# Retimed schedule of the embedding-duo transposes and the MLP steps across batch tiles (DUO_ROUNDS and MLP_ROUNDS)

A Trainium2 kernel in raw Bass, reviewed for correctness before it was run.

## The reference

~~~python
import numpy as np
import jax
import jax.numpy as jnp
def _softmax(x, axis=-1):
    return jax.nn.softmax(x, axis=axis)
def _gelu(x):
    return jax.nn.gelu(x, approximate=True)
def _silu(x):
    return jax.nn.silu(x)
def _sigmoid(x):
    return jax.nn.sigmoid(x)
def _layernorm(x, axis=-1, eps=1e-05):
    m = jnp.mean(x, axis=axis, keepdims=True)
    v = jnp.var(x, axis=axis, keepdims=True)
    return (x - m) / jnp.sqrt(v + eps)
def _scatter_add(tgt, idx, src, axis=0):
    return tgt.at[idx].add(src)
def _segment_sum(src, seg, n):
    return jax.ops.segment_sum(src, seg, n)
kernel_name = 'mk_dlrm_tower_d1_rec_r8_a99a77'
def setup_inputs(seed: int=0):
    np.random.seed(seed)
    _w = jnp.asarray
    def _rec_inputs():
        import jax
        import jax.numpy as jnp
        _tk = jax.random.key(seed)
        dense_ctx = jax.random.normal(jax.random.fold_in(_tk, 190), (2048, 16), jnp.float32)
        ids = jnp.stack([jax.random.randint(jax.random.fold_in(_tk, 200 + f), (2048,), 0, v, jnp.int32) for f, v in enumerate([125000, 1000, 1000, 1000, 12500, 1250, 12500, 1250, 1250, 1000, 1000, 125000, 12500, 125000, 12500, 1000, 1000, 12500, 12500, 12500, 1250, 12500, 1000, 1000, 1250, 1000, 1000, 1000, 1250, 1250, 1250, 1000])], axis=1)
        tbl_0 = 0.05 * jax.random.normal(jax.random.fold_in(_tk, 500 + 0), (125000, 64), jnp.float32)
        tbl_1 = 0.05 * jax.random.normal(jax.random.fold_in(_tk, 500 + 1), (1000, 64), jnp.float32)
        tbl_2 = 0.05 * jax.random.normal(jax.random.fold_in(_tk, 500 + 2), (1000, 64), jnp.float32)
        tbl_3 = 0.05 * jax.random.normal(jax.random.fold_in(_tk, 500 + 3), (1000, 64), jnp.float32)
        tbl_4 = 0.05 * jax.random.normal(jax.random.fold_in(_tk, 500 + 4), (12500, 64), jnp.float32)
        tbl_5 = 0.05 * jax.random.normal(jax.random.fold_in(_tk, 500 + 5), (1250, 64), jnp.float32)
        tbl_6 = 0.05 * jax.random.normal(jax.random.fold_in(_tk, 500 + 6), (12500, 64), jnp.float32)
        tbl_7 = 0.05 * jax.random.normal(jax.random.fold_in(_tk, 500 + 7), (1250, 64), jnp.float32)
        tbl_8 = 0.05 * jax.random.normal(jax.random.fold_in(_tk, 500 + 8), (1250, 64), jnp.float32)
        tbl_9 = 0.05 * jax.random.normal(jax.random.fold_in(_tk, 500 + 9), (1000, 64), jnp.float32)
        tbl_10 = 0.05 * jax.random.normal(jax.random.fold_in(_tk, 500 + 10), (1000, 64), jnp.float32)
        tbl_11 = 0.05 * jax.random.normal(jax.random.fold_in(_tk, 500 + 11), (125000, 64), jnp.float32)
        tbl_12 = 0.05 * jax.random.normal(jax.random.fold_in(_tk, 500 + 12), (12500, 64), jnp.float32)
        tbl_13 = 0.05 * jax.random.normal(jax.random.fold_in(_tk, 500 + 13), (125000, 64), jnp.float32)
        tbl_14 = 0.05 * jax.random.normal(jax.random.fold_in(_tk, 500 + 14), (12500, 64), jnp.float32)
        tbl_15 = 0.05 * jax.random.normal(jax.random.fold_in(_tk, 500 + 15), (1000, 64), jnp.float32)
        tbl_16 = 0.05 * jax.random.normal(jax.random.fold_in(_tk, 500 + 16), (1000, 64), jnp.float32)
        tbl_17 = 0.05 * jax.random.normal(jax.random.fold_in(_tk, 500 + 17), (12500, 64), jnp.float32)
        tbl_18 = 0.05 * jax.random.normal(jax.random.fold_in(_tk, 500 + 18), (12500, 64), jnp.float32)
        tbl_19 = 0.05 * jax.random.normal(jax.random.fold_in(_tk, 500 + 19), (12500, 64), jnp.float32)
        tbl_20 = 0.05 * jax.random.normal(jax.random.fold_in(_tk, 500 + 20), (1250, 64), jnp.float32)
        tbl_21 = 0.05 * jax.random.normal(jax.random.fold_in(_tk, 500 + 21), (12500, 64), jnp.float32)
        tbl_22 = 0.05 * jax.random.normal(jax.random.fold_in(_tk, 500 + 22), (1000, 64), jnp.float32)
        tbl_23 = 0.05 * jax.random.normal(jax.random.fold_in(_tk, 500 + 23), (1000, 64), jnp.float32)
        tbl_24 = 0.05 * jax.random.normal(jax.random.fold_in(_tk, 500 + 24), (1250, 64), jnp.float32)
        tbl_25 = 0.05 * jax.random.normal(jax.random.fold_in(_tk, 500 + 25), (1000, 64), jnp.float32)
        tbl_26 = 0.05 * jax.random.normal(jax.random.fold_in(_tk, 500 + 26), (1000, 64), jnp.float32)
        tbl_27 = 0.05 * jax.random.normal(jax.random.fold_in(_tk, 500 + 27), (1000, 64), jnp.float32)
        tbl_28 = 0.05 * jax.random.normal(jax.random.fold_in(_tk, 500 + 28), (1250, 64), jnp.float32)
        tbl_29 = 0.05 * jax.random.normal(jax.random.fold_in(_tk, 500 + 29), (1250, 64), jnp.float32)
        tbl_30 = 0.05 * jax.random.normal(jax.random.fold_in(_tk, 500 + 30), (1250, 64), jnp.float32)
        tbl_31 = 0.05 * jax.random.normal(jax.random.fold_in(_tk, 500 + 31), (1000, 64), jnp.float32)
        _rk = jax.random.fold_in(_tk, 7)
        W_top1 = 0.0441942 * jax.random.normal(jax.random.fold_in(_tk, 801), (512, 512), jnp.float32)
        W_top2 = 0.0441942 * jax.random.normal(jax.random.fold_in(_tk, 802), (512, 256), jnp.float32)
        W_top3 = 0.0625 * jax.random.normal(jax.random.fold_in(_tk, 803), (256, 1), jnp.float32)
        b_top1 = jnp.zeros((512,), jnp.float32)
        b_top2 = jnp.zeros((256,), jnp.float32)
        return (dense_ctx, ids, tbl_0, tbl_1, tbl_2, tbl_3, tbl_4, tbl_5, tbl_6, tbl_7, tbl_8, tbl_9, tbl_10, tbl_11, tbl_12, tbl_13, tbl_14, tbl_15, tbl_16, tbl_17, tbl_18, tbl_19, tbl_20, tbl_21, tbl_22, tbl_23, tbl_24, tbl_25, tbl_26, tbl_27, tbl_28, tbl_29, tbl_30, tbl_31, W_top1, b_top1, W_top2, b_top2, W_top3)
    dense_ctx, ids, tbl_0, tbl_1, tbl_2, tbl_3, tbl_4, tbl_5, tbl_6, tbl_7, tbl_8, tbl_9, tbl_10, tbl_11, tbl_12, tbl_13, tbl_14, tbl_15, tbl_16, tbl_17, tbl_18, tbl_19, tbl_20, tbl_21, tbl_22, tbl_23, tbl_24, tbl_25, tbl_26, tbl_27, tbl_28, tbl_29, tbl_30, tbl_31, W_top1, b_top1, W_top2, b_top2, W_top3 = _rec_inputs()
    def _L0_rec_setup():
        import jax, jax.numpy as jnp
        import numpy as np
        FIELDS = 32
        EMBED = 64
        BATCH = 1024
        PAIR = FIELDS * (FIELDS - 1) // 2
        def _pair_ids(fields):
            pairs = np.array([(i, j) for i in range(fields - 1) for j in range(i + 1, fields)], dtype=np.int32)
            return (jnp.asarray(pairs[:, 0]), jnp.asarray(pairs[:, 1]))
        key = jax.random.key(seed)
        k1, k2 = jax.random.split(key)
        inputs = jax.random.normal(k1, (BATCH, FIELDS, EMBED), dtype=jnp.float32)
        w = 0.05 * jax.random.normal(k2, (PAIR, EMBED, EMBED), dtype=jnp.float32)
        return {'inputs': inputs, 'w': w}
    _L0_rec_all = _L0_rec_setup()
    _L0_rec_in = {k: v for k, v in _L0_rec_all.items() if k in ('w',)}
    del _L0_rec_all
    return {'dense_ctx': dense_ctx, 'ids': ids, 'tbl_0': tbl_0, 'tbl_1': tbl_1, 'tbl_2': tbl_2, 'tbl_3': tbl_3, 'tbl_4': tbl_4, 'tbl_5': tbl_5, 'tbl_6': tbl_6, 'tbl_7': tbl_7, 'tbl_8': tbl_8, 'tbl_9': tbl_9, 'tbl_10': tbl_10, 'tbl_11': tbl_11, 'tbl_12': tbl_12, 'tbl_13': tbl_13, 'tbl_14': tbl_14, 'tbl_15': tbl_15, 'tbl_16': tbl_16, 'tbl_17': tbl_17, 'tbl_18': tbl_18, 'tbl_19': tbl_19, 'tbl_20': tbl_20, 'tbl_21': tbl_21, 'tbl_22': tbl_22, 'tbl_23': tbl_23, 'tbl_24': tbl_24, 'tbl_25': tbl_25, 'tbl_26': tbl_26, 'tbl_27': tbl_27, 'tbl_28': tbl_28, 'tbl_29': tbl_29, 'tbl_30': tbl_30, 'tbl_31': tbl_31, 'W_top1': W_top1, 'b_top1': b_top1, 'W_top2': W_top2, 'b_top2': b_top2, 'W_top3': W_top3, 'L0_rec_w': _L0_rec_in['w']}
def reference(dense_ctx, ids, tbl_0, tbl_1, tbl_2, tbl_3, tbl_4, tbl_5, tbl_6, tbl_7, tbl_8, tbl_9, tbl_10, tbl_11, tbl_12, tbl_13, tbl_14, tbl_15, tbl_16, tbl_17, tbl_18, tbl_19, tbl_20, tbl_21, tbl_22, tbl_23, tbl_24, tbl_25, tbl_26, tbl_27, tbl_28, tbl_29, tbl_30, tbl_31, W_top1, b_top1, W_top2, b_top2, W_top3, L0_rec_w):
    import jax
    import jax.numpy as jnp
    def _L0_rec_ref(inputs, w):
        import jax, jax.numpy as jnp
        import numpy as np
        FIELDS = 32
        EMBED = 64
        BATCH = 1024
        PAIR = FIELDS * (FIELDS - 1) // 2
        def _pair_ids(fields):
            pairs = np.array([(i, j) for i in range(fields - 1) for j in range(i + 1, fields)], dtype=np.int32)
            return (jnp.asarray(pairs[:, 0]), jnp.asarray(pairs[:, 1]))
        ids_x, ids_y = _pair_ids(FIELDS)
        p = inputs[:, ids_x, :]
        q = inputs[:, ids_y, :]
        pw = jnp.einsum('bpi,pij->bpj', p, w)
        out = jnp.einsum('bpj,bpj->bp', pw, q)
        return out
    e = jnp.stack([tbl_0[ids[:, 0]], tbl_1[ids[:, 1]], tbl_2[ids[:, 2]], tbl_3[ids[:, 3]], tbl_4[ids[:, 4]], tbl_5[ids[:, 5]], tbl_6[ids[:, 6]], tbl_7[ids[:, 7]], tbl_8[ids[:, 8]], tbl_9[ids[:, 9]], tbl_10[ids[:, 10]], tbl_11[ids[:, 11]], tbl_12[ids[:, 12]], tbl_13[ids[:, 13]], tbl_14[ids[:, 14]], tbl_15[ids[:, 15]], tbl_16[ids[:, 16]], tbl_17[ids[:, 17]], tbl_18[ids[:, 18]], tbl_19[ids[:, 19]], tbl_20[ids[:, 20]], tbl_21[ids[:, 21]], tbl_22[ids[:, 22]], tbl_23[ids[:, 23]], tbl_24[ids[:, 24]], tbl_25[ids[:, 25]], tbl_26[ids[:, 26]], tbl_27[ids[:, 27]], tbl_28[ids[:, 28]], tbl_29[ids[:, 29]], tbl_30[ids[:, 30]], tbl_31[ids[:, 31]]], axis=1)
    z = _L0_rec_ref(e, L0_rec_w)
    z = z.reshape(z.shape[0], -1)
    h = jnp.concatenate([z, dense_ctx], axis=1)
    h = jnp.maximum(h @ W_top1 + b_top1, 0.0)
    h = jnp.maximum(h @ W_top2 + b_top2, 0.0)
    y = h @ W_top3
    return y
_drawn_inputs = setup_inputs
def setup_inputs(seed=0):
    import zlib
    import numpy as np
    out = dict(_drawn_inputs(seed))
    spreads = {'b_top1': (0.0, 0.1), 'b_top2': (0.0, 0.1)}
    factors = {'tbl_0': 6.305,
     'tbl_1': 5.962,
     'tbl_2': 5.844,
     'tbl_3': 5.538,
     'tbl_4': 4.872,
     'tbl_5': 6.279,
     'tbl_6': 5.496,
     'tbl_7': 4.922,
     'tbl_8': 5.735,
     'tbl_9': 5.592,
     'tbl_10': 5.69,
     'tbl_11': 5.374,
     'tbl_12': 5.344,
     'tbl_13': 5.157,
     'tbl_14': 5.902,
     'tbl_15': 5.59,
     'tbl_16': 5.172,
     'tbl_17': 5.959,
     'tbl_18': 5.068,
     'tbl_19': 5.357,
     'tbl_20': 5.117,
     'tbl_21': 5.738,
     'tbl_22': 5.961,
     'tbl_23': 5.823,
     'tbl_24': 5.973,
     'tbl_25': 5.197,
     'tbl_26': 5.745,
     'tbl_27': 5.66,
     'tbl_28': 5.843,
     'tbl_29': 5.661,
     'tbl_30': 5.509,
     'tbl_31': 6.114}
    for name, (base, spread) in spreads.items():
        noise = np.random.default_rng([zlib.crc32(name.encode()), seed]).standard_normal(out[name].shape)
        drawn = base * np.exp(spread * noise) if base else spread * noise
        out[name] = jnp.asarray(drawn.astype(out[name].dtype))
    for name, factor in factors.items():
        out[name] = (out[name] * factor).astype(out[name].dtype)
    return out
~~~

## The kernel before

This version passed the check below.

~~~python
from contextlib import ExitStack
import concourse.bass as bass
from concourse import mybir
BATCH, FIELDS, EMBED, CTX = 2048, 32, 64, 16
HID1, HID2 = 512, 256
P = 128
TILE = 512
TILES = BATCH // TILE
SUBS = TILE // P
DUOS = FIELDS // 2
PAIRS = FIELDS * (FIELDS - 1) // 2
KTILES = 4
MLP_STEPS = HID1 // P + HID2 // P + 1
GATHERS = 16 * 2 * SUBS
def pair_index(i, j):
    return i * (FIELDS - 1) - i * (i - 1) // 2 + j - i - 1
def order_units():
    units = [(m, q) for m in range(DUOS - 2, 0, -1) for q in range(DUOS - 1, m, -1)]
    units += [(m, m) for m in range(DUOS - 2, -1, -2)]
    return units + [(0, q) for q in range(DUOS - 1, 0, -1)]
UNITS = order_units()
NUNIT = len(UNITS)
FIRST_OF_DUO = [min(u for u, mq in enumerate(UNITS) if m in mq or (mq[0] == mq[1] == m - 1)) for m in range(DUOS)]
FINAL_OF_DUO = [max(u for u, mq in enumerate(UNITS) if m in mq or (mq[0] == mq[1] == m - 1)) for m in range(DUOS)]
ROUND = 4
ROUNDS = NUNIT // ROUND
ROUNDS_KT = ROUNDS // KTILES
W_PARTS = [(a, min(a + 16, NUNIT)) for a in (0, 1, 3, 6, 10, 15, 21)] + [(a, a + 20) for a in (28, 48, 68, 88, 108)]
W_PARTS = [(a, b) for (a, _), (b, _) in zip(W_PARTS, W_PARTS[1:] + [(NUNIT, 0)])]
MAIN = 3
P_SLOTS = 8
LAG = 4
E_SLOTS = 24
G_SLOTS = 8
def z_row(u, x, upper):
    kt, c = divmod(2 * u + x, 64)
    s, g = divmod(c, 4)
    return kt * P + 32 * g + 2 * s + upper
def w1_rows():
    rows, ctx = [0] * (KTILES * P), 0
    for u, (m, q) in enumerate(UNITS):
        for x in range(2):
            for upper in range(2):
                if m != q:
                    rows[z_row(u, x, upper)] = pair_index(2 * m + x, 2 * q + upper)
                elif upper != x:
                    k = m + 1 - x
                    rows[z_row(u, x, upper)] = pair_index(2 * k, 2 * k + 1)
                else:
                    rows[z_row(u, x, upper)] = PAIRS + ctx
                    ctx += 1
    return rows
DUO_ROUNDS = (-4, -3, -2, -1, 0, 1, 2, 5, 7, 9, 11, 13, 16, 19, 22, 25)
MLP_ROUNDS = (3, 4, 6, 8, 10, 12, 14)
def order_events():
    due = {}
    for t in range(TILES):
        for j, r in enumerate(DUO_ROUNDS):
            m = DUOS - 1 - j
            at = t * NUNIT + ROUND * r if t else FIRST_OF_DUO[m] - (j > 6)
            due.setdefault(at, []).append(("duo", t, m))
        if t:
            for n, r in enumerate(MLP_ROUNDS):
                due.setdefault(t * NUNIT + ROUND * r, []).append(("mlp", t - 1, n))
    ev = []
    for t in range(TILES):
        for u in range(NUNIT):
            ev += due.get(t * NUNIT + u, [])
            ev.append(("unit", t, u))
            if u % ROUND == LAG - 1:
                r = t * ROUNDS + u // ROUND - 1
                if r >= 0:
                    ev.append(("reduce", r // ROUNDS, r % ROUNDS))
                    if r % ROUNDS_KT == ROUNDS_KT - 1:
                        ev.append(("z", r // ROUNDS, r % ROUNDS // ROUNDS_KT))
    ev += [("reduce", TILES - 1, ROUNDS - 1), ("z", TILES - 1, KTILES - 1)]
    return ev + [("mlp", TILES - 1, n) for n in range(MLP_STEPS)]
EVENTS = order_events()
EVICTED = {}
for _e in EVENTS:
    if _e[0] in ("duo", "mlp"):
        EVICTED[_e] = len(EVICTED) + 1
def dlrm_tower(nc, const, ids, wsrc, w1, w2, w3, b1, b2, ctx_t, tables, out):
    F32, I32 = mybir.dt.float32, mybir.dt.int32
    ALU, ACT = mybir.AluOpType, mybir.ActivationFunctionType
    LOW, UP = slice(0, EMBED), slice(EMBED, P)
    with ExitStack() as stack:
        def sb(name, shape, dt=F32):
            return stack.enter_context(nc.sbuf_tensor(name, shape, dt))
        def sem(name):
            return stack.enter_context(nc.semaphore(name))
        const_sb = sb("const_sb", [P, const.shape[1]])
        ident = const_sb[:, 0:P]
        sel = const_sb[:, P:P + 62]
        ctx_sel = const_sb[0:CTX, P + 62:].rearrange("p (g n) -> p g n", n=32)
        idx = sb("idx", [P, TILES, FIELDS * SUBS], I32)
        emb = sb("emb", [P, G_SLOTS, SUBS, P])
        e_t = sb("e_t", [P, E_SLOTS, TILE])
        w_sb = sb("w_sb", [P, NUNIT, P])
        prod = sb("prod", [P, 2 * P_SLOTS, TILE])
        ctx_y = sb("ctx_y", [33, BATCH])
        ctx_sb, y_sb = ctx_y[0:CTX, :], ctx_y[32:33, :]
        z_sb = sb("z_sb", [P, KTILES, TILE])
        h1 = sb("h1", [P, HID1 // P, TILE])
        h2 = sb("h2", [P, HID2 // P, TILE])
        w1_sb = sb("w1_sb", [P, KTILES, HID1])
        w2_sb = sb("w2_sb", [P, HID1 // P, HID2])
        w3_sb = sb("w3_sb", [P, HID2 // P])
        b1_sb = sb("b1_sb", [P, HID1 // P])
        b2_sb = sb("b2_sb", [P, HID2 // P])
        main_ps = stack.enter_context(nc.psum_tensor("main_ps", [P, 2 * MAIN, TILE], F32))
        z_ps = stack.enter_context(nc.psum_tensor("z_ps", [P, TILE], F32))
        x_ps = stack.enter_context(nc.psum_tensor("x_ps", [P, TILE], F32))
        const_in = sem("const_in")
        mlp_in = sem("mlp_in")
        ctx_in = sem("ctx_in")
        idx_in = [sem("idx_first"), sem("idx_rest")]
        w_in = [sem(f"w_in{k}") for k in range(len(W_PARTS))]
        gathered = [sem(f"gathered{s}") for s in range(G_SLOTS)]
        transposed = sem("transposed")
        evicted = sem("evicted")
        mains = sem("mains")
        products = sem("products")
        reduced = sem("reduced")
        z_out = sem("z_out")
        mlp_ps = sem("mlp_ps")
        y_out = sem("y_out")
        block = stack.enter_context(nc.Block())
        def duo_number(t, m):
            return DUOS * t + DUOS - 1 - m
        def e_duo(t, m, n=1):
            s = duo_number(t, m) % E_SLOTS
            return e_t[:, s:s + n, :]
        def mlp_bank(t, n):
            return main_ps[:, n, :] if t == TILES - 1 and n < 2 * MAIN else x_ps[:, :]
        @block.gpsimd
        def _(pool):
            pool.wait_ge(idx_in[0], 16)
            pool.nop(nofuse=True)
            for t in range(TILES):
                if t == 1:
                    pool.wait_ge(idx_in[1], 16)
                    pool.nop(nofuse=True)
                for m in range(DUOS - 1, -1, -1):
                    n = duo_number(t, m)
                    if n >= G_SLOTS:
                        pool.wait_ge(transposed, n - G_SLOTS + 1)
                        pool.nop(nofuse=True)
                    for odd in range(2):
                        f = 2 * m + odd
                        for s in range(SUBS):
                            pool.indirect_dma_start(
                                out=emb[:, n % G_SLOTS, s, odd * EMBED:(odd + 1) * EMBED], out_offset=None,
                                in_=tables[f], in_offset=bass.IndirectOffsetOnAxis(
                                    ap=idx[:, t, f * SUBS + s:f * SUBS + s + 1], axis=0),
                            ).then_inc(gathered[n % G_SLOTS], 16)
            for s in range(G_SLOTS):
                pool.wait_ge(gathered[s], GATHERS * (TILES * DUOS // G_SLOTS))
        @block.sync
        def _(sp):
            sp.dma_start(idx[:, 0, :], ids[:, 0, :]).then_inc(idx_in[0], 16)
            sp.dma_start(const_sb[:, :], const).then_inc(const_in, 16)
            for k, (a, b) in enumerate(W_PARTS):
                sp.dma_start(w_sb[:, a:b, :], wsrc[:, a:b, :]).then_inc(w_in[k], 16)
                if k == 6:
                    sp.dma_start(idx[:, 1:, :], ids[:, 1:, :]).then_inc(idx_in[1], 16)
                    sp.dma_start(ctx_sb[:, :], ctx_t).then_inc(ctx_in, 16)
            for dst, src in ((w1_sb, w1), (w2_sb, w2)):
                sp.dma_start(dst[:, :, :], src).then_inc(mlp_in, 16)
            for dst, src in ((w3_sb, w3), (b1_sb, b1), (b2_sb, b2)):
                sp.dma_start(dst[:, :], src).then_inc(mlp_in, 16)
            sp.wait_ge(evicted, EVICTED["mlp", TILES - 1, MLP_STEPS - 1])
            sp.dma_start(out, y_sb[:, :]).then_inc(y_out, 16)
            sp.wait_ge(y_out, 16)
        @block.tensor
        def _(pe):
            def transpose_duo(t, m):
                n = duo_number(t, m)
                pe.wait_ge(gathered[n % G_SLOTS], GATHERS * (n // G_SLOTS + 1))
                before = EVICTED["duo", t, m] - 1
                if before:
                    pe.wait_ge(evicted, before)
                for s in range(SUBS):
                    last = nc.tensor.transpose(x_ps[:, s * P:(s + 1) * P], emb[:, n % G_SLOTS, s, :], ident)
                last.then_inc(transposed, 1)
            def main_products(t, u):
                m, q = UNITS[u]
                for d in range(DUOS):
                    if FIRST_OF_DUO[d] == u:
                        pe.wait_ge(evicted, EVICTED["duo", t, d])
                for k, (a, _) in enumerate(W_PARTS):
                    if t == 0 and u == a:
                        pe.wait_ge(w_in[k], 16)
                done = NUNIT * t + u - MAIN + 1
                if done > 0:
                    pe.wait_ge(products, done)
                slot = 2 * ((NUNIT * t + u) % MAIN)
                even, odd = (e_duo(t, m + 1), e_duo(t, m)) if m == q else (e_duo(t, m), e_duo(t, m))
                nc.tensor.matmul(main_ps[:, slot, :], w_sb[LOW, u, :], even[LOW, 0, :], start=True, stop=True)
                nc.tensor.matmul(main_ps[:, slot + 1, :], w_sb[UP, u, :], odd[UP, 0, :], start=True, stop=True)\
                  .then_inc(mains, 1)
            def reduce_round(t, r):
                kt = r // ROUNDS_KT
                if r % ROUNDS_KT == 0 and KTILES * t + kt > 0:
                    pe.wait_ge(z_out, KTILES * t + kt)
                pe.wait_ge(products, NUNIT * t + ROUND * (r + 1))
                if r == ROUNDS - 1 and t == 0:
                    pe.wait_ge(ctx_in, 16)
                for k in range(2 * ROUND):
                    c = 2 * ROUND * (r % ROUNDS_KT) + k
                    s, g = divmod(c, 4)
                    last = nc.tensor.matmul(z_ps[32 * g:32 * g + 32, :], sel[:, 30 - 2 * s:62 - 2 * s],
                                            prod[:, (2 * (NUNIT * t + ROUND * r) + k) % (2 * P_SLOTS), :], start=(s == 0), stop=(s == 15 and r < ROUNDS - 1))
                if r == ROUNDS - 1:
                    for g in range(4):
                        last = nc.tensor.matmul(z_ps[32 * g:32 * g + 32, :], ctx_sel[:, g, :],
                                                ctx_sb[:, t * TILE:(t + 1) * TILE], start=False, stop=True)
                last.then_inc(reduced, 1)
            def mlp(t, n):
                bank = mlp_bank(t, n)
                if t == 0 and n == 0:
                    pe.wait_ge(mlp_in, 5 * 16)
                pe.wait_ge(evicted, EVICTED["mlp", t, 0] - 1 if t == TILES - 1 and n else EVICTED["mlp", t, n] - 1)
                if t == TILES - 1:
                    pe.wait_ge(products, NUNIT * TILES)
                if n < HID1 // P:
                    w, x, m = w1_sb, z_sb, n
                elif n < MLP_STEPS - 1:
                    w, x, m = w2_sb, h1, n - HID1 // P
                else:
                    w, x, m = w3_sb, h2, 0
                depth = HID2 // P if x is h2 else KTILES
                for k in range(depth):
                    if n == 0 and k in (0, KTILES - 1):
                        pe.wait_ge(z_out, KTILES * (t + 1) - (k == 0))
                    if n == HID1 // P:
                        pe.wait_ge(evicted, EVICTED["mlp", t, k])
                    if x is h2:
                        pe.wait_ge(evicted, EVICTED["mlp", t, HID1 // P + k])
                        lhs, dst = w3_sb[:, k:k + 1], bank[0:1, :]
                    else:
                        lhs, dst = w[:, k, m * P:(m + 1) * P], bank[:, :]
                    last = nc.tensor.matmul(dst, lhs, x[:, k, :], start=(k == 0), stop=(k == depth - 1))
                last.then_inc(mlp_ps, 1)
            pe.wait_ge(const_in, 16)
            for kind, t, n in EVENTS:
                if kind == "duo":
                    transpose_duo(t, n)
                elif kind == "unit":
                    main_products(t, n)
                elif kind == "reduce":
                    reduce_round(t, n)
                elif kind == "mlp":
                    mlp(t, n)
        @block.vector
        def _(dve):
            for t in range(TILES):
                for u, (m, q) in enumerate(UNITS):
                    n = NUNIT * t + u
                    dve.wait_ge(mains, n + 1)
                    if n >= P_SLOTS:
                        dve.wait_ge(reduced, (n - P_SLOTS) // ROUND + 1)
                    e_q = e_duo(t, m + 1, 2) if m == q else e_duo(t, q).to_broadcast([P, 2, TILE])
                    slot, s = 2 * (n % MAIN), 2 * (n % P_SLOTS)
                    nc.vector.tensor_tensor(prod[:, s:s + 2, :], main_ps[:, slot:slot + 2, :], e_q, ALU.mult)\
                      .then_inc(products, 1)
        @block.scalar
        def _(act):
            def keep_duo(t, m):
                act.wait_ge(transposed, duo_number(t, m) + 1)
                past = duo_number(t, m) - E_SLOTS
                if past >= 0:
                    act.wait_ge(products, NUNIT * (past // DUOS) + FINAL_OF_DUO[DUOS - 1 - past % DUOS] + 1)
                nc.scalar.activation(e_duo(t, m)[:, 0, :], x_ps[:, :], ACT.Copy).then_inc(evicted, 1)
            def z_tile(t, kt):
                act.wait_ge(reduced, ROUNDS * t + ROUNDS_KT * (kt + 1))
                if kt == 0 and t > 0:
                    act.wait_ge(mlp_ps, MLP_STEPS * (t - 1) + HID1 // P)
                nc.scalar.activation(z_sb[:, kt, :], z_ps[:, :], ACT.Copy).then_inc(z_out, 1)
            def mlp(t, n):
                if t == 0 and n == 0:
                    act.wait_ge(mlp_in, 5 * 16)
                act.wait_ge(mlp_ps, MLP_STEPS * t + n + 1)
                bank = mlp_bank(t, n)
                if n < HID1 // P:
                    ins = nc.scalar.activation(h1[:, n, :], bank[:, :], ACT.Relu, bias=b1_sb[:, n:n + 1])
                elif n < MLP_STEPS - 1:
                    m = n - HID1 // P
                    ins = nc.scalar.activation(h2[:, m, :], bank[:, :], ACT.Relu, bias=b2_sb[:, m:m + 1])
                else:
                    ins = nc.scalar.activation(y_sb[:, t * TILE:(t + 1) * TILE], bank[0:1, :], ACT.Copy)
                ins.then_inc(evicted, 1)
            for kind, t, n in EVENTS:
                if kind == "duo":
                    keep_duo(t, n)
                elif kind == "z":
                    z_tile(t, n)
                elif kind == "mlp":
                    mlp(t, n)
def kernel(**inputs):
    import numpy as np
    import concourse.bacc as bacc
    from concourse.bass_utils import run_bass_kernel_spmd
    nc = bacc.Bacc("TRN2", target_bir_lowering=False, num_devices=1)
    a = {k: np.asarray(v) for k, v in inputs.items()}
    rows = w1_rows()
    const = np.zeros((P, P + 62 + 32 * 4), np.float32)
    const[:, :P] = np.eye(P, dtype=np.float32)
    const[:EMBED, P + 30] = 1
    const[EMBED:, P + 31] = 1
    for f in range(CTX):
        g, n = divmod(rows.index(PAIRS + f) % P, 32)
        const[f, P + 62 + 32 * g + n] = 1
    pair = a["L0_rec_w"]
    w = np.zeros((P, NUNIT, P), np.float32)
    for u, (m, q) in enumerate(UNITS):
        if m != q:
            for x in range(2):
                for upper in range(2):
                    w[64 * x:64 * x + 64, u, 64 * upper:64 * upper + 64] = pair[pair_index(2 * m + x, 2 * q + upper)]
        else:
            w[:64, u, 64:] = pair[pair_index(2 * m + 2, 2 * m + 3)]
            w[64:, u, :64] = pair[pair_index(2 * m, 2 * m + 1)].T
    arrays = {
        "const": const,
        "ids": a["ids"].reshape(TILES, SUBS, P, FIELDS).transpose(2, 0, 3, 1).reshape(P, TILES, FIELDS * SUBS),
        "w": w,
        "w1": a["W_top1"][rows].reshape(KTILES, P, HID1).transpose(1, 0, 2),
        "w2": a["W_top2"].reshape(HID1 // P, P, HID2).transpose(1, 0, 2),
        "w3": a["W_top3"].reshape(HID2 // P, P).T,
        "b1": a["b_top1"].reshape(HID1 // P, P).T,
        "b2": a["b_top2"].reshape(HID2 // P, P).T,
        "ctx": a["dense_ctx"].T,
    }
    for f in range(FIELDS):
        arrays[f"tbl_{f}"] = a[f"tbl_{f}"]
    arrays = {f"in_{k}": np.ascontiguousarray(v) for k, v in arrays.items()}
    ap = {k: nc.dram_tensor(k, v.shape, mybir.dt.from_np(v.dtype), kind="ExternalInput").ap()
          for k, v in arrays.items()}
    out = nc.dram_tensor("out_y", (1, BATCH), mybir.dt.float32, kind="ExternalOutput").ap()
    dlrm_tower(nc, ap["in_const"], ap["in_ids"], ap["in_w"], ap["in_w1"], ap["in_w2"], ap["in_w3"], ap["in_b1"],
               ap["in_b2"], ap["in_ctx"], [ap[f"in_tbl_{f}"] for f in range(FIELDS)], out)
    r = run_bass_kernel_spmd(nc, [arrays], core_ids=[0])
    return r.results[0]["out_y"].reshape(BATCH, 1)
~~~

## The change

The change re-spaces the work that the tensor and scalar engines slip between the pair-product units. The duos of the next batch tile are transposed and evicted earlier, from twelve rounds before the tile starts and about two rounds apart, so that the first units of a tile find their embeddings ready. The MLP steps of the previous tile are spread over rounds 3 to 14 to interleave evenly with those duos. The `evicted` targets are still derived from the one event list, and the engines' code is unchanged.

~~~diff
--- before.py
+++ after.py
@@ -49,10 +49,10 @@
                 else:
                     rows[z_row(u, x, upper)] = PAIRS + ctx
                     ctx += 1
     return rows
-DUO_ROUNDS = (-4, -3, -2, -1, 0, 1, 2, 5, 7, 9, 11, 13, 16, 19, 22, 25)
-MLP_ROUNDS = (3, 4, 6, 8, 10, 12, 14)
+DUO_ROUNDS = (-12, -10, -8, -6, -4, -2, 0, 2, 4, 6, 8, 10, 12, 15, 18, 22)
+MLP_ROUNDS = (3, 5, 7, 9, 11, 13, 14)
 def order_events():
     due = {}
     for t in range(TILES):
         for j, r in enumerate(DUO_ROUNDS):
~~~

## The check

The check is the build for the chip, then a run in the instruction-level simulator with its race detector on. The run must end, and the outputs must be finite and agree with the reference within bounds. The ways it can end:

A. it passes
B. a data race: two accesses to the same memory (SBUF, PSUM or DRAM) that nothing orders, a PSUM bank conflict among them
C. a semaphore race: a wait that different increments can meet, or an increment or clear that is not ordered with a wait and can change what the wait sees
D. deadlock or hang: instructions wait on each other for ever, whether the build finds the cycle, the simulator stops, or the run times out
E. NaN or inf turns up in an output or on the way
F. wrong values: finite, but they differ from the reference by more than the check allows
G. a read of memory that was never written or still holds another tile's data, or an access out of bounds
H. the build refuses the kernel: no space, an operand or instruction that the hardware rules do not allow, or a check of the builder such as low-precision accumulation
I. the chip stops the program with an error

## The review, before the run

**Event order, the part the change moves.** `UNITS` has 128 entries. `FIRST_OF_DUO` for m = 15..0 is 0, 0, 1, 3, 6, 10, 15, 21, 28, 36, 45, 55, 66, 78, 91, 112.

Tile 0 places duos at `FIRST_OF_DUO[m] - (j > 6)`, so its last three (j = 13, 14, 15) fall at units 77, 90 and 111. Tile 1 places duos at `t * NUNIT + ROUND * r`. With the new rounds, its first ones fall at 80, 88, 96, 104, 112 and 120. The merged order is therefore duo numbers 13, 16, 17, 14, 18, 19, 15, 20.

With the old rounds tile 1 began at 112, just after 111, and the order was monotone. Later tiles have the same inversion. Duo j = 15 of tile t sits at unit 88, while j = 0 of tile t+1 sits at unit 80.

**Who depends on monotone order.** `EVICTED` is numbered from `EVENTS`, so it follows the new order. `transposed` does not:
- ScalarE uses `act.wait_ge(transposed, duo_number(t, m) + 1)`.
- Pool uses `pool.wait_ge(transposed, n - G_SLOTS + 1)`.

Both treat the count as a duo number. PE increments it once per transpose, in event order.

**Trace at tile 0, unit 80.**
- PE has transposed duos 0 to 13, so `transposed` = 14. ScalarE has evicted them, so `evicted` = 14.
- PE handles ("duo", 1, 15), number 16. Its wait on `gathered[0]` for 384 can be met, because Pool only needs `transposed` >= 9 to gather it. `before` is 14, which is met. `transposed` becomes 15.
- ScalarE's next event is `keep_duo(1, 15)`, which waits for `transposed` >= 17.
- PE runs units 80 to 87 and reduces through round 20. Nothing there needs ScalarE, since `z_out` = 2 already covers round 16.
- At unit 88, `transpose_duo(1, 14)` waits for `evicted` >= 15. `evicted` is 14, and only ScalarE's blocked eviction can raise it.

PE waits for ScalarE's eviction, and ScalarE waits for two more PE transposes. DVE stops with `products` = 88, waiting for `mains` >= 89. Pool stops at n = 23, waiting for `transposed` >= 16. SP waits on the final `evicted`. No other engine increments either semaphore, so the cycle is closed whatever the timing.

**A possible earlier symptom.** At n = 22 Pool waits for `transposed` >= 15 and takes the transpose of duo 16 as proof that duo 14 was consumed. It then gathers over `emb` slot 6 while duo 14 is still unread. PE's read of duo 14 lies beyond its stop at unit 88, so no read conflicts. What remains is a write after a write between two gathers on the Pool queue. PE never waited on duo 14's `gathered[6]` count. A detector that gives no order to DMAs of one queue could report this before the stall, and this is the main rival forecast.

**Checked and found sound:**
- `e_t` slots: duo 24 needs `products` >= 114. It is now due at unit 144, and later reuse also has room.
- Deadlines: positions 0, 8, 16, 24, 32, 40, 48, 60, 72, 88 for j = 6..15 all precede first use.
- `z_sb` reuse: MLP step 3 moves to unit 36, after the z event at unit 35. ScalarE waits for `mlp_ps`, and PE reaches step 3 without needing that `z_out`, so this is tight but sound.
- `z_ps` is held by the `z_out` wait at each new k-tile.
- `x_ps` is serialised by `evicted`, which does follow event order.
- The main PSUM slots and `prod` slots are untouched.
- Weights, row permutation, dtypes and numerics are unchanged.

The place deserving the least trust is the pair formed by `keep_duo`'s `transposed` wait and `transpose_duo`'s `evicted` wait, under the new merged order.

A 2%, B 19%, C 3%, D 72%, E 1%, F 1%, G 1%, H 1%, I 0%

Forecast: D

## The result

The version deadlocked.

~~~text
DeadlockException: Deadlock detected!
simulate(): machine quiescent with 25 timeline(s) still parked — deadlock:
  core 0 I-1736: parked on SemWait { wait: SyncWait { sync_type: semaphore, id: 126, ant_name: Some("evicted"), wait_mode: sem_ge_imm, wait_value: Some(92), wait_reg: None }, receive_overhead_ns: 0 }
  core 0 I-2308: parked on DeviceAcquire { device: Engine { engine: PE, component: WAIT_STAGE }, role: OTHER, parts: DeviceParts { mask: 65535, mode: 0 } }
  core 0 I-2308: parked on SemWait { wait: SyncWait { sync_type: semaphore, id: 126, ant_name: Some("evicted"), wait_mode: sem_ge_imm, wait_value: Some(15), wait_reg: None }, receive_overhead_ns: 29 }
  core 0 I-2309: parked on DeviceAcquire { device: Engine { engine: PE, component: WAIT_STAGE }, role: OTHER, parts: DeviceParts { mask: 65535, mode: 0 } }
  core 0 I-2310: parked on DeviceAcquire { device: Engine { engine: PE, component: WAIT_STAGE }, role: OTHER, parts: DeviceParts { mask: 65535, mode: 0 } }
  core 0 I-2311: parked on DeviceAcquire { device: Engine { engine: PE, component: WAIT_STAGE }, role: OTHER, parts: DeviceParts { mask: 65535, mode: 0 } }
  core 0 I-2313: parked on DeviceAcquire { device: Engine { engine: PE, component: WAIT_STAGE }, role: OTHER, parts: DeviceParts { mask: 65535, mode: 0 } }
  core 0 I-5348: parked on SemWait { wait: SyncWait { sync_type: semaphore, id: 127, ant_name: Some("mains"), wait_mode: sem_ge_imm, wait_value: Some(89), wait_reg: None }, receive_overhead_ns: 11 }
  core 0 I-639: parked on SemWait { wait: SyncWait { sync_type: semaphore, id: 125, ant_name: Some("transposed"), wait_mode: sem_ge_imm, wait_value: Some(16), wait_reg: None }, receive_overhead_ns: 8 }
  core 0 I-6654: parked on SemWait { wait: SyncWait { sync_type: semaphore, id: 125, ant_name: Some("transposed"), wait_mode: sem_ge_imm, wait_value: Some(17), wait_reg: None }, receive_overhead_ns: 8 }
  core 0 I-6656: parked on DeviceAcquire { device: Engine { engine: Activation, component: WAIT_STAGE }, role: OTHER, parts: DeviceParts { mask: 65535, mode: 0 } }
  core 0 I-6658: parked on DeviceAcquire { device: Engine { engine: Activation, component: WAIT_STAGE }, role: OTHER, parts: DeviceParts { mask: 65535, mode: 0 } }
  core 0 I-6660: parked on DeviceAcquire { device: Engine { engine: Activation, component: WAIT_STAGE }, role: OTHER, parts: DeviceParts { mask: 65535, mode: 0 } }
  core 0 I-6662: parked on DeviceAcquire { device: Engine { engine: Activation, component: WAIT_STAGE }, role: OTHER, parts: DeviceParts { mask: 65535, mode: 0 } }
[cut]
~~~

## The repair

A later version passed the same check. Against the failing version:

~~~diff
--- before.py
+++ after.py
@@ -50,14 +50,14 @@
                     rows[z_row(u, x, upper)] = PAIRS + ctx
                     ctx += 1
     return rows
-DUO_ROUNDS = (-12, -10, -8, -6, -4, -2, 0, 2, 4, 6, 8, 10, 12, 15, 18, 22)
-MLP_ROUNDS = (3, 5, 7, 9, 11, 13, 14)
+DUO_ROUNDS = (-8, -6, -4, -3, -1, 1, 3, 5, 7, 9, 11, 13, 15, 17, 19, 21)
+MLP_ROUNDS = (2, 4, 6, 8, 10, 12, 14)
 def order_events():
     due = {}
     for t in range(TILES):
         for j, r in enumerate(DUO_ROUNDS):
             m = DUOS - 1 - j
-            at = t * NUNIT + ROUND * r if t else FIRST_OF_DUO[m] - (j > 6)
+            at = t * NUNIT + ROUND * r if t else min(FIRST_OF_DUO[m] - (j > 6), ROUND * (r + 2) if j > 12 else NUNIT)
             due.setdefault(at, []).append(("duo", t, m))
         if t:
             for n, r in enumerate(MLP_ROUNDS):
~~~

## Which parts matter

Each of these was run through the same check:

- only the part of the repair at lines 53 to 54 (from `DUO_ROUNDS = (-12, -10, -8, -6, -4, -2, 0, 2, 4, 6, 8, 10, 12, 15, 18,`) of the failing version: deadlocked, as before
- only the part of the repair at lines 60 to 60 (from `at = t * NUNIT + ROUND * r if t else FIRST_OF_DUO[m] - (j > 6)`) of the failing version: deadlocked, as before

## Why

**The lines.** The fault is in the new value

`DUO_ROUNDS = (-12, -10, -8, -6, -4, -2, 0, 2, 4, 6, 8, 10, 12, 15, 18, 22)`

together with the unchanged placement `at = t * NUNIT + ROUND * r if t else FIRST_OF_DUO[m] - (j > 6)`.

Tile 0 places its last three duos, numbers 13, 14 and 15, at units 77, 90 and 111. Tile 1 now starts at 128 - 48 = 80, so duos 16 and 17 fall at units 80 and 88. The merged order is 13, 16, 17, 14, 18, 19, 15, 20. Before the change, tile 1 started at 112 and the order followed the duo numbers.

**Why order matters.** PE raises `transposed` by one per duo in event order. ScalarE reads that count as a duo number in `act.wait_ge(transposed, duo_number(t, m) + 1)`, and Pool does the same in `pool.wait_ge(transposed, n - G_SLOTS + 1)`. `EVICTED` is numbered from `EVENTS`, so PE's `evicted` waits follow the new order.

**The two sides in code order.**
- PE's program holds the transpose of 16 at unit 80, then units 80 to 87, then the transpose of 17 at unit 88, then that of 14 at unit 90.
- ScalarE's program holds the eviction of 16 directly before that of 17, with the eviction of 14 after both. No `z` event falls between units 80 and 88.

**The stop.** After duos 0 to 13, both counts are 14. PE transposes 16, which makes `transposed` 15. ScalarE's eviction of 16 needs 17, so two more transposes must come first. PE reaches duo 17, whose `before` is 16 - 1 = 15, while `evicted` is still 14. PE waits for ScalarE's eviction of 16, and ScalarE waits for PE's transposes of 17 and 14.

**The message.** It shows `evicted` at `wait_value: Some(15)` beside PE's `WAIT_STAGE`, and `transposed` at `Some(17)`. The other semaphore waits printed follow from the same stop:
- `mains` at 89 is DVE at n = 88.
- `transposed` at 16 is Pool at n = 23, since 23 - 8 + 1 = 16.
- `evicted` at 92 is SP's final wait, for 64 duos plus 28 MLP steps.

**The repair.** Both parts are needed, and the part runs show it.
- The new rounds alone put tile 1 at units 96 and 104, but tile 0 still has duo 15 at 111. The order is 14, 16, 17, 15.
- The new placement line alone moves tile 0's last duos to units 68, 80 and 96, but tile 1 still starts at 80 and 88. The order is again 14, 16, 17, 15. The line also leaves later tiles alone, where the last duo at 88 would follow the next tile's first at 80.

Together they put tile 0's last duos at 76, 84 and 92, ahead of tile 1's first at 96. In later tiles the last duo is at 84 and the next tile's first again at 96. Duos are transposed in number order once more, so this cures the deadlock and does not merely silence the check. The assumption remains unstated in the waits, however. Numbering `transposed` targets from the event list, for Pool and ScalarE alike, would remove it from those waits (not run).

**Unrelated.** `MLP_ROUNDS` played no part in this stop: the failing version's first MLP event is at unit 128 + 12 = 140, which was never reached. It was not run apart from `DUO_ROUNDS`.

**Not settled.** At n = 22, Pool's wait for 15 is met by duo 16's transpose, so it may gather over duo 14's unread slot. The printed text, which is cut, reports no race there. The messages of the two part runs are not shown.

## On a chip

By the code the cycle is closed whatever the timing, since only ScalarE raises `evicted` and only PE raises `transposed`, so a chip would hang as well. The Trainium skill's page "Debugging Trainium Hangs" lists an unsatisfiable set of semaphore waits among the causes of a kernel hang. No chip run is shown.

## The review in hindsight

The review was right, in both the letter and the mechanism. The deciding step was to merge the two tiles' positions with real numbers ("13, 16, 17, 14, 18, 19, 15, 20") and then ask which semaphores follow that order: "`EVICTED` is numbered from `EVENTS`, so it follows the new order. `transposed` does not".

Its trace gave the wait values that the tool printed: `transposed` 17 for ScalarE, `evicted` 15 for PE, `mains` 89 for DVE and `transposed` 16 for Pool at n = 23.

Its main rival was the overwrite of `emb` slot 6 at n = 22, with 19% on a race. The run ended in the deadlock, and no race appears in the text shown. The review had already argued that PE stops before it reads duo 14. Whether the detector would object to the two gathers by themselves remains open.

Its verdicts on the later tiles, such as the `z_sb` reuse with MLP step 3 at unit 36, were not tested by this run, which stopped in tile 0. No real flaw shows.

## What to carry to other kernels

When a schedule table changes, list the merged event order across neighbouring tiles, at the seam and for the first tile too if it is placed by its own rule. Then find every wait whose target is an item's number while the semaphore only counts completions: such a wait relies on items finishing in number order. Waits numbered from the event list adapt to a new order and waits numbered by item do not, so a mix of the two can close a cycle. After a fix, check both the first tile's seam and the later ones, because here repairing either half alone still deadlocked.
